# A change to a kernel

A Trainium2 kernel in raw Bass. Each change is traced through the code before it is run; then its result is given, and at the end why.

## The inputs

From the reference program:

~~~python
kernel_name = 'mk_xattn_seq_d2_seqx_r4_08a0d3'
~~~

The reference program's inputs, by name, type and shape:

~~~text
x: float32 [16, 512, 256]
ctx_768: float32 [16, 64, 192]
L0_xattn_Wqkv: float32 [256, 768]
L0_xattn_Wproj_sa: float32 [256, 256]
L0_xattn_bproj_sa: float32 [256]
L0_xattn_g1: float32 [256]
L0_xattn_b1: float32 [256]
L0_xattn_Wq_ca: float32 [256, 256]
L0_xattn_Wkv_ca: float32 [192, 512]
L0_xattn_Wproj_ca: float32 [256, 256]
L0_xattn_bproj_ca: float32 [256]
L0_xattn_g2: float32 [256]
L0_xattn_b2: float32 [256]
L0_xattn_Wff1: float32 [256, 1024]
L0_xattn_bff1: float32 [1024]
L0_xattn_Wff2: float32 [1024, 256]
L0_xattn_bff2: float32 [256]
L0_xattn_g3: float32 [256]
L0_xattn_b3: float32 [256]
L1_xattn_W_proj: float32 [192, 256]
L1_xattn_b_proj: float32 [256]
L1_xattn_g_state: float32 [256]
L1_xattn_beta_state: float32 [256]
L1_xattn_g_input: float32 [256]
L1_xattn_beta_input: float32 [256]
L1_xattn_g_out: float32 [256]
L1_xattn_beta_out: float32 [256]
L1_xattn_W_u: float32 [512, 256]
L1_xattn_b_u: float32 [256]
L1_xattn_W_r: float32 [512, 256]
L1_xattn_b_r: float32 [256]
L1_xattn_W_n: float32 [512, 256]
L1_xattn_b_n: float32 [256]
~~~

## The kernel

This version passes the check below. Parts that the changes do not touch are left out, as marked.

~~~python
import concourse.bass as bass
from concourse import mybir
from contextlib import ExitStack
def build(nc, x, ctx_768, l0_wqkv, l0_wproj_sa, l0_bproj_sa, l0_g1, l0_b1, l0_wq_ca, l0_wkv_ca, l0_wproj_ca,
          l0_bproj_ca, l0_g2, l0_b2, l0_wff1, l0_bff1, l0_wff2, l0_bff2, l0_g3, l0_b3, l1_w_proj, l1_b_proj,
          l1_g_state, l1_beta_state, l1_g_input, l1_beta_input, l1_g_out, l1_beta_out, l1_w_u, l1_b_u, l1_w_r,
          l1_b_r, l1_w_n, l1_b_n, out):
    f32 = mybir.dt.float32
    f32r = mybir.dt.float32r
    bf16 = mybir.dt.bfloat16
    ALU = mybir.AluOpType
    ACT = mybir.ActivationFunctionType
    AX = mybir.AxisListType
    B, T, D = x.shape
    C, DC = ctx_768.shape[1:]
    DFF = l0_wff1.shape[1]
    P = 128
    H = 16
    DH = D // H
    NT = T // P
# ... lines 21 to 24 left out
    HG = 4
    NG = H // HG
    NP = H // 2
    QW = 32
    EPS = 1e-5
    ATT_SCALE = float(DH) ** -0.5
    ROUTE_SCALE = float(D) ** -0.5
    MASKED = -1e30
    SA_K = 3 * DH
    SA_KM = SA_K + 2
    CA_K = 6 * DH
    CA_KM = CA_K + 4
    es = ExitStack()
    with es:
        def sb(name, shape, dt=f32):
            return es.enter_context(nc.sbuf_tensor(name, shape, dt))
        def sb_over(name, shape, dt, name2, shape2, dt2):
            with nc.sbuf_tensor(name, shape, dt) as first:
                pass
            return first, sb(name2, shape2, dt2)
        wqkv = sb("wqkv", [P, NF, 3 * D])
        wproj_sa = sb("wproj_sa", [P, NG // 2, D])
        wproj_ca = sb("wproj_ca", [P, NG // 2, D])
        wq_ca = sb("wq_ca", [P, NF, D])
        wkv_ca = sb("wkv_ca", [P, NC, 2 * D])
        wff1_hi = sb("wff1_hi", [P, NF, DFF], f32r)
        wff1_lo = sb("wff1_lo", [P, NF, DFF], f32r)
        wff2_hi = sb("wff2_hi", [P, NFF, D], f32r)
        wff2_lo = sb("wff2_lo", [P, NFF, D], f32r)
        wtok = sb("wtok", [P, NC, D])
        w_u = sb("w_u", [P, 2 * NF, D])
        w_r = sb("w_r", [P, 2 * NF, D])
        w_n = sb("w_n", [P, 2 * NF, D])
        COLS = ["g1", "b1", "g2", "b2", "g3", "b3", "g_state", "beta_state", "g_input", "beta_input",
                "btok", "b_u", "b_r", "b_n"]
        cols_dram = [l0_g1, l0_b1, l0_g2, l0_b2, l0_g3, l0_b3, l1_g_state, l1_beta_state, l1_g_input,
                     l1_beta_input, l1_b_proj, l1_b_u, l1_b_r, l1_b_n]
        cols = sb("cols", [P, len(COLS), NF])
        bff1 = sb("bff1", [P, NFF])
        half_bias = sb("half_bias", [P, 2, NF])
        bproj_sa_row = sb("bproj_sa_row", [P, D])
        bproj_ca_row = sb("bproj_ca_row", [P, D])
        bff2_row = sb("bff2_row", [P, D])
        btok_row = sb("btok_row", [P, D])
        gout_row = sb("gout_row", [P, D])
        bout_row = sb("bout_row", [P, D])
        def col(name, f):
            return cols[:, COLS.index(name), f:f + 1]
        ident = sb("ident", [P, P])
        ident_bf = sb("ident_bf", [P, P], bf16)
        mask_bf = sb("mask_bf", [P, P], bf16)
        maskT_bf = sb("maskT_bf", [P, P], bf16)
        neg_half = sb("neg_half", [P, NT])
        mark = sb("mark", [P, 1])
        xs = sb("xs", [P, NT, D])
        NORMS = ("ln1", "ln2", "ln3", "psn", "inn", "fin")
        stats_of = sb("stats", [P, len(NORMS), NT, 6])
        mv_of = sb("mv", [P, len(NORMS), NT, 2])
        ve_of = sb("ve", [P, len(NORMS), NT])
        rstd_of = sb("rstd", [P, len(NORMS), NT])
        xh = sb("xh", [P, NT, D])
        x_ln = xh
        hT_a = sb("hT_a", [P, NF, T])
        hidden_sb = hT_a
        psnT = hT_a
        hT = sb("hT", [P, NF, T])
        h3_parts, weighed_sb = sb_over("h3_parts", [P, 2, NF, T], f32r, "weighed_sb", [P, 2, 2, T], f32)
        h3_hi, h3_lo = h3_parts[:, 0], h3_parts[:, 1]
        parts = sb("parts", [P, 2, NF, T], f32r)
        part_hi, part_lo = parts[:, 0, :, :], parts[:, 1, :, :]
        att2T = part_hi.bitcast(f32)
        q_st = sb("q_st", [P, NP, T], f32r)
        k_st = sb("k_st", [P, NP, T], f32r)
        q2_st = sb("q2_st", [P, NP, T], f32r)
        gT_lo = q2_st
        v_sa = sb("v_sa", [P, NT, H, QW])
        negm = sb("negm", [P, NT, H])
        negm2 = sb("negm2", [P, NT, H])
        nm2 = sb("nm2", [P, NT, 2, H], f32r)
        nmT = sb("nmT", [2 * H, T], f32r)
        gT_hi, probs = sb_over("gT_hi", [P, NFF, T], f32r, "probs", [P, 2, HG, T], f32)
        ff_f32 = probs[:, :, :, :].rearrange("p w f t -> p w (f t)")
        turned, packed = weighed_sb[:, 0], weighed_sb[:, 1]
        inv = sb("inv", [P, T // QW])
        attT = sb("attT", [P, NG // 2, T])
        ctx_sb = sb("ctx_sb", [P, DC])
        ctxT = sb("ctxT", [P, NC, P])
        k2_hi = sb("k2_hi", [P, NF, C], f32r)
        k2_lo = sb("k2_lo", [P, NF, C], f32r)
        k2_st = sb("k2_st", [P, NP, 2 * C], f32r)
        v_ca = sb("v_ca", [P, NP, 2 * QW])
        tokT = sb("tokT", [P, NF, C])
        tok = sb("tok", [P, D])
        rmax = sb("rmax", [P, 2 * NT])
        rden = sb("rden", [P, 2 * NT])
        route = turned[:, 0, 0:NT * C].rearrange("p (t c) -> p t c", c=C)
        routeT = turned[:, 0, NT * C:NT * C + 2 * P].rearrange("p (i c) -> p i c", c=P)
        gates = sb("gates", [P, 4, NF, T])
        xT, t_r, t_u, cand = (gates[:, k, :, :] for k in range(4))
        probs2 = gates[:, :, :, :].rearrange("p k f t -> p (k f) t")
        routed = cand.rearrange("p a (b d) -> p (a b) d", d=D)
        y_sb = t_r.rearrange("p a (b d) -> p (a b) d", d=D)
        d_q = nc.dram_tensor("d_q", [2, D, T], f32, kind="Internal").ap()
        d_k = nc.dram_tensor("d_k", [2, D, T], f32, kind="Internal").ap()
        d_q2 = nc.dram_tensor("d_q2", [2, D, T], f32, kind="Internal").ap()
        d_k2 = nc.dram_tensor("d_k2", [2, D, C], f32, kind="Internal").ap()
        bank = [es.enter_context(nc.psum_tensor(f"bank{k}", [P, 512], f32)) for k in range(3)]
        acc = [es.enter_context(nc.psum_tensor("acc0", [P, 512], f32))]
        wide = [es.enter_context(nc.psum_tensor(f"wide{k}", [P, 2, 512], f32)) for k in range(2)]
        MAX_UNITS = []
        for qb in range(NT):
            per = T // ((qb + 1) * P)
            MAX_UNITS += [(qb, h, per) for h in range(0, H, 2 * per)]
        ST_UNITS = [(g, kb, pr) for g in range(NG) for kb in range(NT) for pr in range(2)]
# ... lines 139 to 164 left out
        at = 0
# ... lines 166 to 172 left out
        for text, more in (("Bpsn_stat BxT", 2), ("Broute", 2), ("Bpsn_norm", 1), ("BpsnT", 1), ("BrouteT", 1),
                           ("Brouted Bra.0 Binn_stat", 1), ("Bra.1 Binn_norm", 1), ("BinnT Aload_x", 1), ("Brb.0", 1),
                           ("Brb.1", 1), ("Bu.0", 1), ("Bu.1", 1)):
# ... lines 176 to 186 left out
        def sem(name, per):
            PER[name] = per
            S[name] = es.enter_context(nc.semaphore(name))
# ... lines 190 to 197 left out
        for name, per in [
# ... lines 199 to 220 left out
        ]:
            sem(name, per)
# ... lines 223 to 270 left out
        for ring, tiles, of in (("bank", bank, BANK_OF), ("acc", acc, ACC_OF), ("wide", wide, WIDE_OF)):
# ... lines 272 to 312 left out
                name, c = BY_STEPS[use]
                eng.wait_ge(S[name], n(name, now.batch("A"), c))
            else:
                j = PHASES[now.phase][0]
                ahead = sum(FILLS.get((phase, ring, k), 0) for phase, (at, _) in PHASES.items()
                            if at < j and phase != "loop")
                name = f"{ring}_full{k}"
                eng.wait_ge(S[name], n(name, (now.j, max(0, min(j, B - 3))), ahead + fills))
            return TILES[ring][k]
        def outs_batch(now, b, use):
            if use == "q2":
                return now.batch("P"), 0
            if use == "q":
                return (now.batch("B"), 1) if now.phase not in ("fill0", "fill1") else (None, 0)
            return b, 1
        def run(eng, now, steps):
            for phase, (_, order) in PHASES.items():
                now.phase = phase
                if phase == "loop":
                    for now.j in range(B - 3):
                        for stage, name, i in order:
                            if name in steps:
                                steps[name](now.batch(stage), i)
                    now.j = 0
                else:
                    for stage, name, i in order:
                        if name in steps:
                            steps[name](now.batch(stage), i)
        first_in = es.enter_context(nc.semaphore("first_in"))
        w_in = es.enter_context(nc.semaphore("w_in"))
        prepared = es.enter_context(nc.semaphore("prepared"))
        zeroed = es.enter_context(nc.semaphore("zeroed"))
        consts = es.enter_context(nc.semaphore("consts"))
        consts_dve = es.enter_context(nc.semaphore("consts_dve"))
        N_ZERO, N_CONST, N_CONST_DVE, N_PREPARED = 6, 5, 10, 5
        N_FIRST = 16 * (len(COLS) + 2)
        N_LOAD = 16 * (6 + 6 + 2 * NC + 2 * 2 * HG)
        block = es.enter_context(nc.Block())
        x_v = x.rearrange("b (t p) d -> b p t d", p=P)
        out_v = out.rearrange("b (t p) d -> b p t d", p=P)
        @block.sync
        def _(sp):
            loads = {first_in: 0, w_in: 0}
            def load(dst, src, arrived=w_in):
                loads[arrived] += 16
                sp.dma_start(dst, src).then_inc(arrived, 16)
            load(wqkv[:, :, :], l0_wqkv.rearrange("(f p) n -> p f n", p=P), first_in)
            sp.dma_start(x_ln[:, :, :], x_v[0]).then_inc(S["x_in"], 16)
            with nc.allow_non_contiguous_dma(reason="vectors over features, once"):
                for i, v in enumerate(cols_dram):
                    load(cols[:, i, :], v.rearrange("(f p) -> p f", p=P), first_in)
                load(bff1[:, :], l0_bff1.rearrange("(f p) -> p f", p=P), first_in)
            assert loads[first_in] == N_FIRST
            def load_rest(b, _):
                if now.phase != "fill0":
                    return
                for row, v in ((bproj_sa_row, l0_bproj_sa), (bproj_ca_row, l0_bproj_ca), (bff2_row, l0_bff2),
                               (btok_row, l1_b_proj), (gout_row, l1_g_out), (bout_row, l1_beta_out)):
                    load(row[:, :], v.rearrange("(a n) -> a n", a=1).broadcast_to((P, D)))
                for k, w in enumerate((l0_wff1, l0_wff2)):
                    load(ff_f32[:, k].rearrange("p (f n) -> p f n", n=w.shape[1]),
                         w.rearrange("(f p) n -> p f n", p=P))
                for dst, w in ((wq_ca, l0_wq_ca), (w_u, l1_w_u), (w_r, l1_w_r), (w_n, l1_w_n)):
                    load(dst[:, :, :], w.rearrange("(f p) n -> p f n", p=P))
                for c in range(NC):
                    load(wkv_ca[0:CK[c], c, :], l0_wkv_ca[c * P:c * P + CK[c], :])
                    load(wtok[0:CK[c], c, :], l1_w_proj[c * P:c * P + CK[c], :])
                for dst, w in ((wproj_sa, l0_wproj_sa), (wproj_ca, l0_wproj_ca)):
                    wv = w.rearrange("(q e j d) n -> e j d q n", e=2, j=HG, d=DH)
                    for j in range(HG):
                        for e in range(2):
                            row = j * QW + e * DH
                            load(dst[row:row + DH, :, :], wv[e, j])
# ... lines 386 to 412 left out
            def stack(b, name, dram, slots, dst, base_odd):
                for p in range(2):
# ... lines 415 to 417 left out
                    src = dram[p].rearrange("(m e d) t -> e d m t", e=2, d=DH)
                    for slot in range(3):
                        if slots[slot] == p:
                            for e in range(2):
                                row = e * base_odd + slot
                                sp.dma_start(dst[row:row + 3 * DH - slot:3, :, :].bitcast(f32), src[e])\
# ... lines 424 to 436 left out
            def stack_k2(b, _):
                for p, part in enumerate(("hi", "lo")):
                    out_sem = f"k2_{part}_out"
                    sp.wait_ge(S[out_sem], n(out_sem, b, 16))
                    src = d_k2[p].rearrange("(m e d) c -> e d m c", e=2, d=DH)
                    for slot, of in enumerate((1, 0, 0)):
                        if of == p:
                            for e in range(2):
                                row = e * 3 * DH + slot
                                for half in range(2):
                                    heads = slice(4 * half, 4 * half + 4)
                                    sp.dma_start(k2_st[row:row + 3 * DH - slot:3, heads, e * C:e * C + C].bitcast(f32),
                                                 src[e][:, heads, :]).then_inc(S["k2_stacked"], 16)
            def maxima(b, ready, done, dst, row_of):
                sp.wait_ge(S[ready], n(ready, b, 1))
                for part in range(4):
                    row = row_of(part)
                    sp.dma_start(dst[row:row + 1, :, :].bitcast(f32), nmT[part * NP:part * NP + NP, :].bitcast(f32))\
                      .then_inc(S[done], 16)
            run(sp, now, {
                "load_p": load_p, "load_ctx": load_ctx, "load_x": load_x, "load_rest": load_rest,
                "q": lambda b, _: parts_out(b, "q", d_q),
                "k": lambda b, _: parts_out(b, "k", d_k),
                "q2": lambda b, _: parts_out(b, "q2", d_q2),
                "stack": stack_a, "k2": k2_out, "k2_stack": stack_k2,
                "stack2": lambda b, _: stack(b, "q2", d_q2, Q_SLOTS, q2_st, 3 * DH),
                "negm": lambda b, _: maxima(b, "nmT_done", "max_stacked", q_st, lambda p: p // 2 * 64 + SA_K + p % 2),
                "negm2": lambda b, _: maxima(b, "nmT2_done", "max2_stacked", q2_st, lambda p: CA_K + p),
            })
        @block.gpsimd
        def _(pool):
            for tile in (v_sa, ident, ident_bf, mask_bf, maskT_bf, v_ca):
                pool.memset(tile[:], 0.0).then_inc(zeroed, 1)
            pool.memset(neg_half[:, :], -0.5).then_inc(consts, 1)
            pool.wait_ge(zeroed, N_ZERO)
            pool.affine_select(out=ident[:, :], in_=ident[:, :], compare_op=ALU.not_equal, fill=1.0, base=0,
                               pattern=[[-1, P]], channel_multiplier=1).then_inc(consts, 1)
            pool.affine_select(out=ident_bf[:, :], in_=ident_bf[:, :], compare_op=ALU.not_equal, fill=1.0, base=0,
                               pattern=[[-1, P]], channel_multiplier=1).then_inc(consts, 1)
            pool.affine_select(out=mask_bf[:, :], in_=mask_bf[:, :], compare_op=ALU.is_ge, fill=MASKED, base=0,
                               pattern=[[-1, P]], channel_multiplier=1).then_inc(consts, 1)
            pool.affine_select(out=maskT_bf[:, :], in_=maskT_bf[:, :], compare_op=ALU.is_ge, fill=MASKED, base=0,
                               pattern=[[1, P]], channel_multiplier=-1).then_inc(consts, 1)
            pool.wait_ge(consts, N_CONST)
            now = Now()
            def root(ln):
                k = NORMS.index(ln)
                def step(b, _):
                    pool.wait_ge(S[f"{ln}_var"], n(f"{ln}_var", b, NT + 1))
                    pool.tensor_tensor(rstd_of[:, k, :], ve_of[:, k, :], neg_half[:, :], ALU.pow)\
                        .then_inc(S[f"{ln}_rstd"], 1)
                return step
            def bias(tile, row, ready, count, done):
                def step(b, _):
                    pool.wait_ge(S[ready], n(ready, b, count))
                    for t in range(NT):
                        last = pool.tensor_tensor(tile[:, t, :], tile[:, t, :], row[:, :], ALU.add)
                    last.then_inc(S[done], 1)
                return step
            def finish(b, _):
                pool.wait_ge(S["fin_norm"], n("fin_norm", b, NT))
                for t in range(NT):
                    last = pool.tensor_tensor(y_sb[:, t, :], y_sb[:, t, :], gout_row[:, :], ALU.mult)
                last.then_inc(S["gained"], 1)
                pool.wait_ge(S["gained"], n("gained", b, 1))
                for t in range(NT):
                    last = pool.tensor_tensor(y_sb[:, t, :], y_sb[:, t, :], bout_row[:, :], ALU.add)
                last.then_inc(S["y_done"], 1)
                pool.wait_ge(S["y_done"], n("y_done", b, 1))
                pool.dma_start(out_v[b[0] + b[1]], y_sb[:, :, :]).then_inc(S["y_stored"], 16)
                pool.wait_ge(S["y_stored"], n("y_stored", b, 16))
                pool.tensor_tensor(mark[:, :], neg_half[:, 0:1], neg_half[:, 0:1], ALU.mult).then_inc(S["y_left"], 1)
            run(pool, now, {**{f"{ln}_stat": root(ln) for ln in NORMS},
                            "bias_a": bias(xs, bproj_sa_row, "x_res_in", 16, "x_biased"),
# ... lines 511 to 513 left out
        @block.scalar
        def _(act):
            act.wait_ge(first_in, N_FIRST)
            act.wait_ge(consts_dve, N_CONST_DVE)
            act.wait_ge(consts, N_CONST)
            now = Now()
            def turned(use, dst, done, gain, bias):
                def step(b, _):
                    for f in range(NF):
                        ps = full(act, now, (use, f))
                        act.activation(dst[:, f, :], ps[:, :], ACT.Identity, scale=col(gain, f), bias=col(bias, f))\
                           .then_inc(S[done], 1)
                return step
            def turned_high(b, _):
                for f in range(NF):
                    ps = full(act, now, ("ln3T", f))
                    for dst, done in ((hT, "h3"), (h3_hi, "h3_hi_done")):
                        act.activation(dst[:, f, :], ps[:, :], ACT.Identity, scale=col("g3", f), bias=col("b3", f))\
                           .then_inc(S[done], 1)
            def high(use, before):
                def step(b, _):
                    for f in range(NF):
                        ps = full(act, now, (use, f))
                        ob, own = outs_batch(now, b, use)
                        if ob is not None and f == 0:
                            act.wait_ge(S[f"{before}_lo_done"], n(f"{before}_lo_done", ob, own * NF))
                            act.wait_ge(S[f"{before}_hi_out"], n(f"{before}_hi_out", ob, own * 16 * NF))
                        act.activation(part_hi[:, f, :], ps[:, :], ACT.Copy).then_inc(S[f"{use}_hi_done"], 1)
                return step
            def values(b, i):
                ps = full(act, now, ("v", i))
                for t in range(2):
                    last = act.activation(v_sa[:, 2 * i + t, :, 0:DH],
                                          ps[:, t * D:t * D + D].rearrange("p (h d) -> p h d", h=H), ACT.Copy)
                last.then_inc(S["v_done"], 1)
            def ctx_turned(b, _):
                ps = full(act, now, ("ctxT", 0))
                act.activation(ctxT[:, 0, :], ps[:, 0:P], ACT.Copy)
                act.activation(ctxT[0:CK[1], 1, :], ps[0:CK[1], P:2 * P], ACT.Copy).then_inc(S["ctxT_done"], 1)
            def keys2_high(b, _):
                ps = full(act, now, ("k2", 0))
                act.activation(k2_hi[:, :, :], ps[:, 0:NF * C].rearrange("p (f c) -> p f c", f=NF), ACT.Copy)\
                   .then_inc(S["k2_hi_done"], 1)
            def values2(b, _):
                ps = full(act, now, ("v2", 0))
                for e in range(2):
                    rows = slice(e * C, e * C + C)
                    act.activation(v_ca[rows, :, e * QW:e * QW + DH],
                                   ps[rows, 0:D].rearrange("p (t e d) -> p e t d", e=2, d=DH)[:, e], ACT.Copy)\
                       .then_inc(S["v2_done"], 1)
            def tokens_turned(b, _):
                ps = full(act, now, ("tokT", 0))
                for f in range(NF):
                    act.activation(tokT[:, f, :], ps[:, f * C:f * C + C], ACT.Identity, bias=col("btok", f))\
                       .then_inc(S["tokT_done"], 1)
            def maxima(use, done):
                def step(b, _):
                    ps = full(act, now, (use, 0))
                    act.activation(nmT[:, :], ps[0:2 * H, :], ACT.Copy).then_inc(S[done], 1)
                return step
            def exps(b, st):
                kb = st % NT
                if st == 0 and now.phase == "fill1":
                    act.wait_ge(prepared, N_PREPARED)
                for pr in range(2):
# ... lines 579 to 581 left out
                    act.activation(probs[:, st % 2, 2 * pr:2 * pr + 2, kb * P:T], ps[:, :, 0:T - kb * P], ACT.Exp,
# ... lines 583 to 611 left out
                def step(b, f):
                    ps = full(act, now, (use, f))
                    act.activation(dst[:, f, :], ps[:, :], ACT.Tanh, scale=0.5, bias=half_bias[:, i, f:f + 1])\
                       .then_inc(S[done], 1)
                return step
            def candidate(b, f):
                ps = full(act, now, ("n", f))
                act.activation(cand[:, f, :], ps[:, :], ACT.Tanh, bias=col("b_n", f)).then_inc(S["cand_done"], 1)
            run(act, now, {
                "ln1T": turned("ln1T", hT_a, "h1", "g1", "b1"),
                "q": high("q", "q2"), "k": high("k", "q"), "q2": high("q2", "k"),
                "v": values, "ctxT": ctx_turned, "k2": keys2_high, "v2": values2, "tokT": tokens_turned,
                "ln2T": turned("ln2T", hT, "h2", "g2", "b2"),
                "ln3T": turned_high,
                "psnT": turned("psnT", psnT, "psn_done", "g_state", "beta_state"),
                "innT": turned("innT", hT, "inn_done", "g_input", "beta_input"),
                "negm": maxima("negmT", "nmT_done"), "negm2": maxima("negm2T", "nmT2_done"),
                "st": exps, "st2": exps2,
                "ff1": gelu, "xT": state_turned, "route": route_exps, "routeT": route_turned,
                "rb": gate(0, "r", t_r, "tr_done"), "u": gate(1, "u", t_u, "tu_done"), "n": candidate,
            })
        @block.vector
        def _(dve):
            dve.memset(k_st[:, :, :].bitcast(f32), 1.0).then_inc(consts_dve, 1)
            dve.memset(k2_st[:, :, :].bitcast(f32), 0.0).then_inc(consts_dve, 1)
            dve.wait_ge(consts_dve, 2)
            dve.memset(k2_st[CA_K:CA_K + 2, :, 0:C].bitcast(f32), 1.0).then_inc(consts_dve, 1)
            dve.memset(k2_st[CA_K:CA_KM, :, C:2 * C].bitcast(f32), 1.0).then_inc(consts_dve, 1)
            dve.wait_ge(consts_dve, 4)
            dve.memset(k2_st[CA_K:CA_K + 2, :, C:2 * C].bitcast(f32), 0.0).then_inc(consts_dve, 1)
            dve.wait_ge(zeroed, N_ZERO)
            dve.memset(v_sa[:, :, :, DH:DH + 1], 1.0).then_inc(consts_dve, 1)
            dve.memset(v_ca[0:C, :, DH:DH + 1], 1.0).then_inc(consts_dve, 1)
            dve.memset(v_ca[C:2 * C, :, QW + DH:QW + DH + 1], 1.0).then_inc(consts_dve, 1)
            dve.wait_ge(first_in, N_FIRST)
            dve.tensor_scalar(half_bias[:, 0, :], cols[:, COLS.index("b_r"), :], 0.5, None, ALU.mult)\
               .then_inc(consts_dve, 1)
            dve.tensor_scalar(half_bias[:, 1, :], cols[:, COLS.index("b_u"), :], 0.5, None, ALU.mult)\
               .then_inc(consts_dve, 1)
            now = Now()
            def new_state(t):
                _, k, _, _ = PLACE[now.phase, ("new", t // 2)]
                return bank[k][:, (t % 2) * D:(t % 2) * D + D]
            def stat(ln, src, ready=None):
                k = NORMS.index(ln)
                stats, mv, ve = stats_of[:, k], mv_of[:, k], ve_of[:, k]
                def step(b, _):
                    if ready is not None:
                        dve.wait_ge(S[ready[0]], n(ready[0], b, ready[1]))
                    for t in range(NT):
                        if ln == "fin" and t % 2 == 0:
                            full(dve, now, ("new", t // 2))
                        dve.bn_stats(stats[:, t, :], src(t))
                    dve.drain()
                    for t in range(NT):
                        dve.bn_aggr(mv[:, t, :], stats[:, t, :]).then_inc(S[f"{ln}_var"], 1)
                    dve.wait_ge(S[f"{ln}_var"], n(f"{ln}_var", b, NT))
                    dve.tensor_scalar(ve[:, :], mv[:, :, 1], EPS, None, ALU.add).then_inc(S[f"{ln}_var"], 1)
                return step
            def norm(ln, src, dst):
                k = NORMS.index(ln)
                mv, rstd = mv_of[:, k], rstd_of[:, k]
                def step(b, _):
# ... lines 675 to 699 left out
            def maximum(b, u):
                qb, h, per = MAX_UNITS[u]
                w = (qb + 1) * P
                ps = full(dve, now, ("max", u))
                dve.tensor_reduce(negm[:, qb, h:h + 2 * per].rearrange("p (m e) -> p e m", e=2),
                                  ps[:, :, 0:per * w].rearrange("p a (h w) -> p a h w", w=w), AX.X, ALU.max,
# ... lines 706 to 721 left out
            def normalise(use, turned, packed, att, names):
                blocked, inverted, divided, done = names
                blocks = turned.rearrange("p (t r) -> p t r", r=QW)
                pairs = packed.rearrange("p (t e r) -> p e t r", e=2, r=DH)
                def step(b, g):
# ... lines 727 to 731 left out
                    dve.reciprocal(inv[:, :], blocks[:, :, DH]).then_inc(S[inverted], 1)
# ... lines 733 to 735 left out
                    dve.tensor_tensor(pairs[:, g % 2], blocks[:, :, 0:DH],
                                      inv[:, :].unsqueeze(2).to_broadcast([P, T // QW, DH]), ALU.mult)\
# ... lines 738 to 803 left out
                    dve.tensor_tensor(h3_lo[:, f, :], hT[:, f, :], h3_hi[:, f, :].bitcast(f32), ALU.subtract)\
                       .then_inc(S["h3_lo_done"], 1)
            def hidden_low(b, f):
                dve.wait_ge(S["gelu_hi"], n("gelu_hi", b, f + 1))
                dve.tensor_tensor(gT_lo[:, f, :], hidden_sb[:, f % 2, :], gT_hi[:, f, :].bitcast(f32), ALU.subtract)\
                   .then_inc(S["gelu_lo"], 1)
            def of(tile):
                return lambda t: tile[:, t, :]
            run(dve, now, {
                "ln1_stat": stat("ln1", of(x_ln), ("x_in", 16)), "ln1_norm": norm("ln1", of(x_ln), x_ln),
                "ln2_stat": stat("ln2", of(xs), ("x1_done", 2)), "ln2_norm": norm("ln2", of(xs), xh),
                "ln3_stat": stat("ln3", of(xs), ("x2_done", 2)), "ln3_norm": norm("ln3", of(xs), xh),
                "psn_stat": stat("psn", of(xs), ("x3_done", NT)), "psn_norm": norm("psn", of(xs), xh),
                "inn_stat": stat("inn", of(routed), ("routed_done", NT)), "inn_norm": norm("inn", of(routed), xh),
                "fin_stat": stat("fin", new_state), "fin_norm": norm("fin", new_state, y_sb),
                "q": low("q", "q2_lo_out"), "k": low("k", "q_lo_out"), "q2": low("q2", "k_lo_out"),
                "k2": keys2_low, "tok": tokens, "max": maximum, "max2": maximum2,
                "split_max": split_max(negm, "max_done", len(MAX_UNITS), "nm_hi_done", "nm_lo_done"),
                "negm2": split_max(negm2, "max2_done", NT, "nm2_hi_done", "nm2_lo_done"),
                "norm": normalise("pv", turned[:, 0, :], packed[:, 0, :], attT,
                                  ("pv_turned", "sum_inv", "pv_divided", "att_done")),
                "norm2": normalise("pv2", turned[:, 1, :], packed[:, 1, :], att2T,
                                   ("pv2_turned", "sum2_inv", "pv2_divided", "att2_done")),
                "proj": residual("proj", xs, "x_biased", "x1_done"),
                "prepare": prepare, "ln3T": h3_low, "ff1": hidden_low,
                "proj2": residual("proj2", xs, "x1b_done", "x2_done"), "ff2": hidden_residual,
                "route": route_max, "routeT": route_sum, "routed": routed_norm, "rb": reset, "n": update,
            })
        @block.tensor
        def _(pe):
            pe.wait_ge(first_in, N_FIRST)
            pe.wait_ge(consts, N_CONST)
            pe.wait_ge(consts_dve, N_CONST_DVE)
            now = Now()
            def turn(use, src, ready):
                def step(b, _):
                    for f in range(NF):
                        ps = free(pe, now, b, (use, f))
                        for t in range(NT):
                            if f == 0:
                                pe.wait_ge(S[ready], n(ready, b, t + 1))
                            last = pe.transpose(ps[:, t * P:t * P + P], src[:, t, f * P:f * P + P], ident[:, :])
                        last.then_inc(filled(now, (use, f)), 1)
                return step
            def project_T(use, w, at, rhs, ready):
                def step(b, _):
                    for f in range(NF):
                        ps = free(pe, now, b, (use, f))
                        for kt in range(NF):
                            pe.wait_ge(S[ready], n(ready, b, kt + 1))
                            last = pe.matmul(ps[:, :], w[:, kt, at + f * P:at + f * P + P], rhs[:, kt, :],
                                             start=(kt == 0), stop=(kt == NF - 1))
                        last.then_inc(filled(now, (use, f)), 1)
                return step
            def values(b, i):
                ps = free(pe, now, b, ("v", i))
                for t in (2 * i, 2 * i + 1):
                    for kt in range(NF):
                        last = pe.matmul(ps[:, (t % 2) * D:(t % 2) * D + D], hT_a[:, kt, t * P:t * P + P],
                                         wqkv[:, kt, 2 * D:3 * D], start=(kt == 0), stop=(kt == NF - 1))
                last.then_inc(filled(now, ("v", i)), 1)
            def ctx_turn(b, _):
                ps = free(pe, now, b, ("ctxT", 0))
                pe.wait_ge(S["ctx_in"], n("ctx_in", b, 32))
                for c in range(NC):
                    last = pe.transpose(ps[0:CK[c], c * P:c * P + P], ctx_sb[:, c * P:c * P + CK[c]], ident[:, :])
                last.then_inc(filled(now, ("ctxT", 0)), 1)
            def ctx_features(use, w):
                def step(b, _):
                    ps = free(pe, now, b, (use, 0))
                    pe.wait_ge(S["ctxT_done"], n("ctxT_done", b, 1))
                    for f in range(NF):
                        for c in range(NC):
                            last = pe.matmul(ps[:, f * C:f * C + C], w[0:CK[c], c, f * P:f * P + P],
                                             ctxT[0:CK[c], c, 0:C], start=(c == 0), stop=(c == NC - 1))
                    last.then_inc(filled(now, (use, 0)), 1)
                return step
            def ctx_rows(use, w, at):
                def step(b, _):
                    ps = free(pe, now, b, (use, 0))
                    for c in range(NC):
                        last = pe.matmul(ps[:, 0:D], ctxT[0:CK[c], c, :], w[0:CK[c], c, at:at + D],
                                         start=(c == 0), stop=(c == NC - 1))
                    last.then_inc(filled(now, (use, 0)), 1)
                return step
            def scores(b, u):
                if u == 0:
                    pe.wait_ge(S["q_stacked"], n("q_stacked", b, PER["q_stacked"]))
                    pe.wait_ge(S["k_stacked"], n("k_stacked", b, PER["k_stacked"]))
                qb, h0, per = MAX_UNITS[u]
                w = (qb + 1) * P
                ps = free(pe, now, b, ("max", u))
                for i in range(2 * per):
# ... lines 897 to 906 stand in the diff
                    pe.wait_ge(S["q2_stacked"], n("q2_stacked", b, PER["q2_stacked"]))
                    pe.wait_ge(S["k2_stacked"], n("k2_stacked", b, PER["k2_stacked"]))
                ps = free(pe, now, b, ("max2", t))
                for m in range(NP):
                    at = (m % 4) * 2 * C
                    last = pe.matmul(ps[:, m // 4, at:at + 2 * C], q2_st[0:CA_K, m, t * P:t * P + P],
                                     k2_st[0:CA_K, m, :], start=True, stop=True)
                last.then_inc(filled(now, ("max2", t)), 1)
            def turn_max(use, ready):
                def step(b, _):
                    ps = free(pe, now, b, (use, 0))
                    pe.wait_ge(S[ready], n(ready, b, 1))
                    for t in range(NT):
                        last = pe.transpose(ps[0:2 * H, t * P:t * P + P],
                                            nm2[:, t, :, :].bitcast(f32).rearrange("p a h -> p (a h)"), ident[:, :])
                    last.then_inc(filled(now, (use, 0)), 1)
                return step
            def scores_T(b, st):
                g, kb = st // NT, st % NT
                if st == 0:
                    pe.wait_ge(S["max_stacked"], n("max_stacked", b, 64))
                for pr in range(2):
                    u = 2 * st + pr
                    ps = free(pe, now, b, ("st", u))
                    m = (HG * g + 2 * pr) // 2
# ... lines 932 to 939 stand in the diff
                if st == 0:
                    pe.wait_ge(S["v_done"], n("v_done", b, 2))
                ps = free(pe, now, b, ("pv", g)) if kb == 0 else acc[0]
                pe.wait_ge(S["exp_done"], n("exp_done", b, 2 * st + 2))
                for j in range(HG):
                    last = pe.matmul(ps[j * QW:j * QW + QW, kb * P:T], v_sa[:, kb, HG * g + j, :],
                                     probs[:, st % 2, j, kb * P:T], start=(kb == 0), stop=(kb == NT - 1))
                last.then_inc(S["pv_used"], 1)
            def scores2_T(b, u):
                if u == 0:
                    pe.wait_ge(S["max2_stacked"], n("max2_stacked", b, 64))
                ps = free(pe, now, b, ("st2", u))
                for i in range(2):
                    last = pe.matmul(ps[:, i, :], k2_st[0:CA_KM, 2 * u + i, :], q2_st[0:CA_KM, 2 * u + i, :],
                                     start=True, stop=True)
                last.then_inc(filled(now, ("st2", u)), 1)
            def weigh2(b, g):
                if g == 0:
                    pe.wait_ge(S["v2_done"], n("v2_done", b, 2))
                ps = free(pe, now, b, ("pv2", g))
                pe.wait_ge(S["exp2_done"], n("exp2_done", b, g + 1))
                for i in range(2):
                    last = pe.matmul(ps[i * 2 * QW:i * 2 * QW + 2 * QW, :], v_ca[:, 2 * g + i, :],
                                     probs2[:, 2 * g + i, :], start=True, stop=True)
                last.then_inc(filled(now, ("pv2", g)), 1)
            def project_out(use, w, src, done):
                def step(b, i):
                    ps = free(pe, now, b, (use, i))
                    for t in (2 * i, 2 * i + 1):
                        for q in range(NG // 2):
                            if t == 0:
                                pe.wait_ge(S[done], n(done, b, q + 1))
                            last = pe.matmul(ps[:, (t % 2) * D:(t % 2) * D + D], src[:, q, t * P:t * P + P],
                                             w[:, q, :], start=(q == 0), stop=(q == NG // 2 - 1))
                    last.then_inc(filled(now, (use, i)), 1)
                return step
            def hidden(b, f):
                ps = free(pe, now, b, ("ff1", f))
                first = True
                for kt in range(NF):
                    cols_f = slice(f * P, f * P + P)
# ... lines 981 to 991 left out
            def hidden_out(b, t):
                ps = free(pe, now, b, ("ff2", t))
                tokens = slice(t * P, t * P + P)
# ... lines 995 to 1004 left out
            def prepare(b, _):
                if now.phase == "fill0":
                    pe.wait_ge(w_in, N_LOAD)
                    pe.wait_ge(prepared, N_PREPARED)
# ... lines 1009 to 1017 left out
            def route_turn(b, _):
                ps = free(pe, now, b, ("routeT", 0))
                pe.wait_ge(S["rexp_done"], n("rexp_done", b, NT))
                for i in range(2):
                    last = pe.transpose(ps[:, i * P:i * P + P],
                                        turned[:, 0, 2 * i * C:2 * i * C + 2 * C], ident[:, :])
                last.then_inc(filled(now, ("routeT", 0)), 1)
            def route_tokens(b, _):
                pe.wait_ge(S["routeT_done"], n("routeT_done", b, 1))
                pe.wait_ge(S["tok_done"], n("tok_done", b, 1))
                for i in range(2):
                    ps = free(pe, now, b, ("routed", i))
                    rows = slice(i * C, i * C + C)
                    for t in (i, i + 2):
                        last = pe.matmul(ps[:, (t // 2) * D:(t // 2) * D + D], routeT[rows, t // 2, :], tok[rows, :],
# ... lines 1033 to 1047 left out
            def new_turn(b, _):
                for i in range(2):
# ... lines 1050 to 1052 left out
                    for t in (2 * i, 2 * i + 1):
                        for f in range(NF):
                            at = (t % 2) * D + f * P
                            last = pe.transpose(ps[:, at:at + P], cand[:, f, t * P:t * P + P], ident[:, :])
# ... lines 1057 to 1099 left out
~~~

## The check

Each version is built for the chip and then run in the instruction-level simulator with its race detector on. The run must end, and the outputs must be finite and agree with the reference within bounds. A version can fail by a data race, a semaphore race, a deadlock, NaN or inf, wrong values, a read of memory that it has not written, or a refusal by the build. The simulator fills memory that was never written with NaN and refuses most reads of bytes that still belong to an earlier tile.

## Change 1, to the kernel above

~~~diff
--- before.py
+++ after.py
@@ -897,10 +897,12 @@
                     e, m, at = i % 2, (h0 + i) // 2, (i // 2) * w
                     pe.matmul(ps[:, e, at:at + w], q_st[64 * e:64 * e + SA_K, m, qb * P:qb * P + P],
                               k_st[64 * e:64 * e + SA_K, m, 0:w], start=(i < 2), stop=False)
-                for e in range(2):
-                    diagonal = ps[:, e, 0:per * w].rearrange("p (h w) -> p h w", w=w)[:, :, qb * P:w]
-                    last = pe.matmul(diagonal, ident_bf[:, :], mask_bf[:, :].unsqueeze(1).to_broadcast([P, per, P]),
-                                     start=False, stop=True)
+                for e, r in ((0, 0), (1, 1), (0, 1), (1, 0)):
+                    rows = slice(64 * r, 64 * r + 64)
+                    diagonal = ps[:, e, 0:per * w].rearrange("p (h w) -> p h w", w=w)[:, :, qb * P + 64 * r:w]
+                    last = pe.matmul(diagonal, ident_bf[rows, :],
+                                     mask_bf[rows, 64 * r:P].unsqueeze(1).to_broadcast([64, per, P - 64 * r]),
+                                     start=False, stop=(e != r))
                 last.then_inc(filled(now, ("max", u)), 1)
             def scores2(b, t):
                 if t == 0:
@@ -932,8 +934,10 @@
                     for i in range(2):
                         pe.matmul(ps[:, i, 0:T - kb * P], k_st[64 * i:64 * i + SA_KM, m, kb * P:kb * P + P],
                                   q_st[64 * i:64 * i + SA_KM, m, kb * P:T], start=True, stop=False)
-                    for i in range(2):
-                        last = pe.matmul(ps[:, i, 0:P], ident_bf[:, :], maskT_bf[:, :], start=False, stop=True)
+                    for i, r in ((0, 0), (1, 1), (0, 1), (1, 0)):
+                        rows, w = slice(64 * r, 64 * r + 64), 64 + 64 * r
+                        last = pe.matmul(ps[:, i, 0:w], ident_bf[rows, :], maskT_bf[rows, 0:w], start=False,
+                                         stop=(i != r))
                     last.then_inc(filled(now, ("st", u)), 1)
             def weigh(b, st):
                 g, kb = st // NT, st % NT
~~~

### Trace

1. The diff has two hunks.
- Hunk 1, in `scores`: the two K=128 mask matmuls (one per `e`) become four K=64 matmuls over (e, r) = (0,0), (1,1), (0,1), (1,0). They read `ident_bf[rows, :]` and `mask_bf[rows, 64*r:P]` and write half `e` of the `wide` tile `ps`. The stop flag becomes `e != r`, and the increment of `filled` stays on `last`.
- Hunk 2, in `scores_T`: the same split with `maskT_bf[rows, 0:w]`, where w = 64 + 64r, writing `ps[:, i, 0:w]`. The increment again stays on `last`.

2. Sizes come first. `values` puts `(t % 2) * D` to `+ D` into one bank, and `normalise` and `route_turn` use NT as 4. This gives 2D = 512, D = 256, DH = 16, T = 512, NT = 4, SA_K = 48, SA_KM = 50. A `wide` tile is `[P, 2, 512]` f32, or 4 KiB per partition. With 3 `bank`, 1 `acc` and 2×2 `wide` banks, all 8 PSUM banks are used. `ps[:, 0]` and `ps[:, 1]` are therefore two separate banks, and every `e` or `i` names one bank.

3. Does hunk 1 still add the same mask? `mask_bf` keeps 0 where p - j >= 0 and holds MASKED where j > p.
- Rows 0 to 63 (r = 0) may be masked in any of the columns 0 to 127. The code takes `mask_bf[0:64, 0:128]`, all of them.
- Rows 64 to 127 (r = 1) are masked only for j > 64 at the least. The code takes columns 64 to 127, and the omitted part is zero.

The destination slice `[:, :, qb*P + 64*r:w]` has width w - qb*P - 64r = 128 - 64r, which equals the moving operand's P - 64r. At qb = 0, per = 4, w = 128, it is 4×128 for r = 0 and 4×64 for r = 1. At qb = 1, per = 2, w = 256, the r = 1 slice is columns 192 to 255 of each head. At qb = 3, per = 1, w = 512, it is columns 448 to 511. The `ident_bf[rows, :]` operand is [64, 128], so all 128 output partitions are written and the other half's rows receive an added zero. The values hold.

4. Does hunk 2 still add the same mask? `maskT_bf` holds MASKED where j < p. Rows 0 to 63 are masked within columns 0 to 63, and w = 64 covers that. Rows 64 to 127 are masked in columns up to 126, and w = 128 covers that. At kb = 3, `ps[:, i, 0:128]` is the whole written range T - kb*P = 128, so no column outside it is touched. The values hold.

5. Are the accumulate bits right? In `scores`, `start=(i < 2)` opens each bank once, at i = 0 for bank 0 and i = 1 for bank 1. All later writes have start False. At qb = 0 the heads i = 0, 2, 4, 6 fill columns 0 to 511 of bank 0, and their bits are set before any mask write. The mask matmuls then add. Stop is True at (0,1) for bank 0 and at (1,0) for bank 1, the last write in each bank, and the PSUM page gives `last_mm` no effect on the chip. In `scores_T`, `start=True` occurs once per bank. Nothing is cleared midway.

6. Are the operands legal? The stationary and moving operands share start partition 0 or 64, both bf16, with K = 64. Output columns number at most 512, inside one bank. A broadcast read by `unsqueeze(1).to_broadcast` is still a moving operand of [64, per, 128 - 64r]. `ident_bf`, `mask_bf` and `maskT_bf` are written by the pool engine, and the tensor engine opens with `pe.wait_ge(consts, N_CONST)`, where N_CONST = 5 counts the `neg_half` memset and four selects. No unwritten byte is read.

7. Which row tile does each write come from? The old sequence sent `q_st[64*e:64*e + SA_K]` into bank `e`, so bank 0 was fed only by row tile 0 and bank 1 only by row tile 64. The mask matmul had K = 128 and occupied every row group, so it shared rows with whatever came before. The new sequence is:
- (0,0): rows 0-63, bank 0
- (1,1): rows 64-127, bank 1
- (0,1): rows 64-127, bank 0
- (1,0): rows 0-63, bank 1

Bank 0 is now written from both row tiles with nothing between except (1,1), and bank 1 likewise. The Trainium skill's page on PSUM says that different row tiles may not access the same bank at once, that software must synchronise them, and that such writes into one bank and quadrant raise the collision error.

8. Can the two bank 0 writes really overlap? Take the first unit, qb = 0, per = 4. (0,0) streams 4×128 = 512 columns on rows 0-63. (1,1) uses the other row group, so by the page on the tensor engine it may start about 4 ns later; it streams 4×64 = 256 columns. (0,1) needs rows 64-127, free once (1,1) has streamed 256 columns. At that point (0,0) still has about 256 columns to write into bank 0. (0,1) writes bank 0 on all four quadrants too. Interleaving by `(1, 1)` does not cover the gap, because that instruction is half as long as the one it should hide. In-order start and completion on this queue does not mean that the earlier write is finished when the later one starts.

9. Do the same-bank pairs in hunk 2 fare better? (0,0) is 64 columns and (1,1) 128, so (0,1) starts after (0,0) has streamed. But (1,0) needs only rows 0-63, which (0,0) freed long ago, so it can start right behind (0,1), just when (1,1) stops streaming and is still draining into bank 1. No margin is enforced there either. Earlier score writes are a further case: the i = 1 score matmul (rows 64, bank 1) precedes (1,1) on the same rows, which is harmless, and (0,0) follows row tile 0 in bank 0, also harmless.

10. Is there any semaphore between these writes? The only increment in the group is `last.then_inc(filled(now, ("max", u)), 1)` after the fourth matmul, and no `pe.wait_ge` stands inside either loop. So nothing orders (0,0) with (0,1), or (1,1) with (1,0).

11. Does the single increment still cover the group for its reader? Matmuls complete in program order, so the increment on (1,0) stands for all four. The vector engine's `full(dve, now, ("max", u))` and the `exps` read are covered, and counts are unchanged at one per unit. No deadlock or semaphore race follows.

12. Weighing: arithmetic, bits, shapes, constants and counts all hold. The remaining fault is two tensor-engine writes from different row tiles into one PSUM bank with no wait, met in the first `max` unit of the first batch and again in every later unit. It does not depend on data. A race detector that counts bank conflicts should report it before any output is compared. The remaining doubt is whether the simulator treats writes on one queue as ordered. The forecast is a PSUM bank conflict, reported as a data race.

Verdict before the run: it fails with a data race (chance of passing: 17 in 100).

### Result

The version failed with a data race.

~~~text
PsumBankConflict: PSUM bank conflict (core 0): PE WRITE(wide0) and the earlier PE WRITE(wide0) both use PSUM bank 4, partitions 0-31, and nothing orders them: the earlier instruction is PE instruction #33 and engine PE is only synchronized with PE instructions through #16. PSUM collision: two Tensor Engine matmuls from different row tiles (stationary operands at SBUF partitions 0 and 64, tiling mode 64x128) write the same PSUM bank quadrant (partitions 0-127 and 0-127) without ordering. The PE array runs different row tiles of one tiling mode concurrently; on trn2 this is NRT error 1004 (PSUM_COLLISION) at 4 or more fp32 columns per matmul and silently wrong sums at 1-2 columns.
Prior Instruction I-10820 :  PE Matmult out=[dt.float32@wide0_set:[[1024, 128], [1, 512]]] in=[dt.bfloat16@mask_bf_set:[[128, 64], [0, 4], [1, 128]], dt.bfloat16@ident_bf_set:[[128, 64], [1, 128]]] start_tensor_calc=False stop_tensor_calc=False tile_size=(64, 128) tile_position=(0, 0) 
Current Instruction I-10822 :  PE Matmult out=[dt.float32@wide0_set+64:[[1024, 128], [128, 4], [1, 64]]] in=[dt.bfloat16@mask_bf_set+8256:[[128, 64], [0, 4], [1, 64]], dt.bfloat16@ident_bf_set+8192:[[128, 64], [1, 128]]] start_tensor_calc=False stop_tensor_calc=True tile_size=(64, 128) tile_position=(64, 0) 
~~~

## Trying a fix

Steps 7, 8 and 10 found this: I-10820 is (0, 0) on rows 0-63 and I-10822 is (0, 1) on rows 64-127, both writing `wide0` bank 4 unordered. A repair needs a completion wait between the pairs, also in `scores_T`, the slip of step 9.

~~~diff
--- before.py
+++ after.py
@@ -899,4 +899,6 @@
                               k_st[64 * e:64 * e + SA_K, m, 0:w], start=(i < 2), stop=False)
                 for e, r in ((0, 0), (1, 1), (0, 1), (1, 0)):
+                    if (e, r) == (0, 1):
+                        pe.drain()
                     rows = slice(64 * r, 64 * r + 64)
                     diagonal = ps[:, e, 0:per * w].rearrange("p (h w) -> p h w", w=w)[:, :, qb * P + 64 * r:w]
@@ -936,4 +938,6 @@
                                   q_st[64 * i:64 * i + SA_KM, m, kb * P:T], start=True, stop=False)
                     for i, r in ((0, 0), (1, 1), (0, 1), (1, 0)):
+                        if (i, r) == (0, 1):
+                            pe.drain()
                         rows, w = slice(64 * r, 64 * r + 64), 64 + 64 * r
                         last = pe.matmul(ps[:, i, 0:w], ident_bf[rows, :], maskT_bf[rows, 0:w], start=False,
~~~

Before the drain each bank is written from one row tile only; after it, from the other only. The drain holds (0, 1) and (1, 0) until both earlier writes are complete. Masks, flags and semaphore counts stay as they were, and the increment on `last` still follows all four writes. The risk is that the detector credits a drain on the vector engine, as in `stat`, but not on the tensor engine. Chance of passing: 85 in 100.

The patched version passed the check.

The run confirms that a `pe.drain()` before `(0, 1)` orders the two row tiles for the detector, with masks, flags and counts unchanged; the patched version was not run on a chip. The patch cures the fault and keeps all four K = 64 matmuls, but gives up any overlap between the two pairs. Both hunks were patched together, so the run does not prove that the drain in `scores_T` was needed. The words "the slip of step 9" are wrong if read as a fault in that step: step 9 rightly says that no margin is enforced in `scores_T`.

## Why change 1 failed

The deciding rule is in the message and on the Trainium skill's page on PSUM: different row tiles may not write one bank at once, and software must order them. The passing kernel wrote the mask with `ident_bf[:, :]`, K = 128. That spans both row halves, so these mask writes were not two row tiles of one tiling mode. A chip can meet this fault when the two writes overlap: the page and the message both give error 1004 at 4 or more fp32 columns.

The trace in hindsight. The forecast was right. Step 7 decided it by listing row tile against bank for the four matmuls, and step 10 closed the absence of a wait.

Step 2 is false in one support: "`normalise` and `route_turn` use NT as 4". `normalise`, in its printed lines, uses only `T // QW` and fixes no NT. `route_turn` does bear it out: it reads 4·C columns in two pairs, and `route` holds NT·C. The value 4 is not upset by this.

The timing margins in steps 8 and 9 were estimates, not run. The result settles the doubt in step 12: queue order on the tensor engine does not count as ordering between row tiles. The second place, in `scores_T`, was not reported by the failing run; the patched version drains there too.

To carry over. When a matmul is split over row tiles, list the stationary start partition beside the output bank for each matmul: two row tiles of one tiling mode that write one PSUM bank and quadrant need an ordering between them.
